# A change to a kernel

A Trainium2 kernel in raw Bass. Each change is traced through the code before it is run; then its result is given, and at the end why.

## The inputs

The reference program's inputs, by name, type and shape:

~~~text
x: float32 [128, 32, 512]
cond_128: float32 [128, 128]
fside_S_0: float32 [32]
L0_cond_W0: float32 [128, 128]
L0_cond_b0: float32 [128]
L0_cond_W1: float32 [128, 128]
L0_cond_b1: float32 [128]
L0_cond_W2: float32 [128, 8]
L0_cond_b2: float32 [8]
L0_cond_weight: float32 [8, 32, 32, 1]
L0_cond_bias_k: float32 [8, 32]
L0_attn_Wq: float32 [512, 512]
L0_attn_Wk: float32 [512, 128]
L0_attn_Wv: float32 [512, 128]
L0_attn_Wo: float32 [512, 512]
L0_cond2_weight: float32 [32, 8, 9]
L0_cond2_c_weight: float32 [32, 128]
L0_ffn_base_W: float32 [512, 512]
L0_ffn_base_b: float32 [512]
L0_ffn_router_W: float32 [15, 512]
L0_ffn_router_b: float32 [15]
L0_ffn_A: float32 [8, 16, 512]
L0_ffn_B: float32 [8, 512, 16]
L0_ffn_expert_map: int32 [15]
~~~

## The kernel

This version passes the check below. Parts that the changes do not touch are left out, as marked.

~~~python
from contextlib import ExitStack
import numpy as np
import concourse.bass as bass
from concourse import mybir
F32 = mybir.dt.float32
F32R = mybir.dt.float32r
BF16 = mybir.dt.bfloat16
I32 = mybir.dt.int32
ALU = mybir.AluOpType
ACT = mybir.ActivationFunctionType
AX = mybir.AxisListType
P = 128
B = 128
S = 32
D = 512
NB = P // S
G = B // NB
HD = 16
HALF = HD // 2
NKV = 8
NQ = 4
HK = NKV // 2
KC = D // P
PH = 4
TAPS = 9
PAD = 4
SHIFTS = 3
CG = 8
NE = 8
RANK = 16
NR = 2 * NE - 1
NAR = 144
BASE6 = 3 * P
LORA_SCALE = 2.0
NCOND = 8
MASKED = -1e30
C_ID = 0
C_CAUSAL = C_ID + P
C_KV = C_CAUSAL + S
C_SEQ = C_KV + HK
C_COS = C_SEQ + NB
C_SIN = C_COS + HD
C_E = C_SIN + HD
C_N = C_E + NE
def constants():
# ... lines 46 to 54 left out
    c[:, C_COS:C_SIN] = np.tile(np.cos(angle), 2)
# ... lines 56 to 58 left out
def live(u):
    return not isinstance(u, int) or 0 <= u < G
def peeled(t, n):
    return isinstance(t, int) and t == n
def wait(eng, sem, count):
    if not isinstance(count, int) or count > 0:
        eng.wait_ge(sem, count)
def build(nc, x, cond, fside, cW0, cb0, cW1, cb1, cW2, cb2, cweight, cbias, Wq, Wk, Wv, Wo,
          convw, convc, baseW, baseb, routerW, routerb, loraA, loraB, emap, const, out):
    with ExitStack() as ctx:
        def sb(name, shape, dt=F32):
            return ctx.enter_context(nc.sbuf_tensor(name, shape, dt))
        def sem(name):
            return ctx.enter_context(nc.semaphore(name))
# ... lines 73 to 76 left out
        query16 = sb("query16", [P, P], BF16)
        causal16 = sb("causal16", [P, D], BF16)
        wqkv_hi = sb("wqkv_hi", [P, KC, D + 2 * P], F32R)
        wqkv_lo = sb("wqkv_lo", [P, KC, D + 2 * P], F32R)
        wo_hi = sb("wo_hi", [P, NQ, D], F32R)
        wo_lo = sb("wo_lo", [P, NQ, D], F32R)
        ffn_hi = sb("ffn_hi", [P, PH, D + NAR], F32R)
        ffn_lo = sb("ffn_lo", [P, PH, D + NAR], F32R)
        base_hi, ar_hi = ffn_hi[:, :, 0:D], ffn_hi[:, :, D:D + NAR]
        base_lo, ar_lo = ffn_lo[:, :, 0:D], ffn_lo[:, :, D:D + NAR]
        lora_hi = sb("lora_hi", [P, D], F32R)
        lora_lo = sb("lora_lo", [P, D], F32R)
        mixw = sb("mixw", [P, G, NB, S])
        mixb = sb("mixb", [P, B * S])
        scratch = sb("scratch", [P, B * S])
# ... lines 92 to 151 left out
        xm = sb("xm", [P, D])
# ... lines 153 to 160 left out
        vS = sb("vS", [P, P])
        vB = sb("vB", [P, NB, 2, HK * HD])
        mx = sb("mx", [P, NB * NKV])
        sm = sb("sm", [P, NB * NKV])
        rz = sb("rz", [P, NB * NKV])
        oT_hi = sb("oT_hi", [P, NQ, NB, S], F32R)
        oT_lo = sb("oT_lo", [P, NQ, NB, S], F32R)
        x1p = sb("x1p", [P, PH, P + 2])
        x1 = x1p[:, :, 1:P + 1]
        xc = scratch[0:SHIFTS * S, 0:NB * PH * P].rearrange("p (q n) -> p q n", n=P)
        z_hi = sb("z_hi", [P, PH, P], F32R)
        z_lo = sb("z_lo", [P, PH, P], F32R)
        arS = sb("arS", [P, NAR])
        lg = sb("lg", [P, NR])
        ex = sb("ex", [P, NR])
        exZ = sb("exZ", [P, 1])
        exR = sb("exR", [P, 1])
        top = sb("top", [P, 1])
        top2 = sb("top2", [P, 8])
        rest = sb("rest", [P, NR])
        sel = sb("sel", [P, NR])
        selE = sb("selE", [P, NE, NR])
        we = sb("we", [P, NE])
        hw = sb("hw", [P, NE, RANK])
        hwT_hi = sb("hwT_hi", [P, P], F32R)
        hwT_lo = sb("hwT_lo", [P, P], F32R)
        mixb_dram = nc.dram_tensor("mixb_dram", [B, S], F32, kind="Internal").ap()
        v_dram = nc.dram_tensor("v_dram", [P, P], F32, kind="Internal").ap()
        x1_dram = nc.dram_tensor("x1_dram", [NB * PH, CG * PH, P + 2], F32, kind="Internal").ap()
        mixw_dram = nc.dram_tensor("mixw_dram", [B, S, S], F32, kind="Internal").ap()
        bank = [ctx.enter_context(nc.psum_tensor(f"bank{i}", [P, 512], F32)) for i in range(0)]
        ps = ctx.enter_context(nc.psum_tensor("ps", [P, 8, 512], F32))
        names = ("const cond cc fside cW0 cW1 cW2 cb0 cb1 cb2 cbias cw cwL wq0 wq1 wq2 wq3 wkv wo base A B R convw basebB "
                 "routerbB emap").split()
        ld = {n: sem("ld_" + n) for n in names}
        cT_ps, cT_sb, cc_ps, cc_sb = sem("cT_ps"), sem("cT_sb"), sem("cc_ps"), sem("cc_sb")
        mixb_in2, wq_lo_pool, pads_sb, q_ps = sem("mixb_in2"), sem("wq_lo_pool"), sem("pads_sb"), sem("q_ps")
        h1_ps, h1_sb, h2_ps, h2_sb = sem("h1_ps"), sem("h1_sb"), sem("h2_ps"), sem("h2_sb")
        lg_ps, aM, aE, aZ, att_sb = sem("lg_ps"), sem("aM"), sem("aE"), sem("aZ"), sem("att_sb")
# ... lines 200 to 203 left out
        warm_sb, aggw_ps, aggw_act, aggw_dve = sem("warm_sb"), sem("aggw_ps"), sem("aggw_act"), sem("aggw_dve")
        mixw_zero, mixw_out1, mixw_out, mixw0_sb = sem("mixw_zero"), sem("mixw_out1"), sem("mixw_out"), sem("mixw0_sb")
        mixw_in2, mixw_in = sem("mixw_in2"), sem("mixw_in")
        cwB_sb, cwR_ps, attE0, weighed_sb, mix0_sb = sem("cwB_sb"), sem("cwR_ps"), sem("attE0"), sem("weighed_sb"), sem("mix0_sb")
# ... lines 208 to 213 left out
        xm_in, xr_in, out_st = sem("xm_in"), sem("xr_in"), sem("out_st")
        x1_out, xc_in, zT_ps, x1pad_sb, cvZ_sb = sem("x1_out"), sem("xc_in"), sem("zT_ps"), sem("x1pad_sb"), sem("cvZ_sb")
        y_ps, ys_sb, y_hi_sb, y_lo_sb = sem("y_ps"), sem("ys_sb"), sem("y_hi_sb"), sem("y_lo_sb")
        qkv_ps, rope_t, qk_sb = sem("qkv_ps"), sem("rope_t"), sem("qk_sb")
        vS_sb, v_out, vB_in = sem("vS_sb"), sem("v_out"), sem("vB_in")
        qT_ps, kT_ps, qT_sb, kT_sb = sem("qT_ps"), sem("kT_ps"), sem("qT_sb"), sem("kT_sb")
        s_ps, mx_sb, sx_sb, p_sb = sem("s_ps"), sem("mx_sb"), sem("sx_sb"), sem("p_sb")
        sm_sb, rz_sb, pn0_sb, pn_sb = sem("sm_sb"), sem("rz_sb"), sem("pn0_sb"), sem("pn_sb")
        pT_ps, pT_sb, o_ps = sem("pT_ps"), sem("pT_sb"), sem("o_ps")
        oT_hi_sb, oT_lo_sb = sem("oT_hi_sb"), sem("oT_lo_sb")
        wo_ps, x1_sb, x1b_sb, x1c_sb = sem("wo_ps"), sem("x1_sb"), sem("x1b_sb"), sem("x1c_sb")
        z_ps, zs_sb, z_hi_sb, z_lo_sb = sem("z_ps"), sem("zs_sb"), sem("z_hi_sb"), sem("z_lo_sb")
        convW_sb, fsideR_sb = sem("convW_sb"), sem("fsideR_sb")
        ar_ps, ar_sb, lg_sb, top_sb = sem("ar_ps"), sem("ar_sb"), sem("lg_sb"), sem("top_sb")
        ex_sb, top2_sb, rest_sb, sel_sb, selE_sb = sem("ex_sb"), sem("top2_sb"), sem("rest_sb"), sem("sel_sb"), sem("selE_sb")
        we_sb, hw_sb, hwT_ps, hwT_hi_sb, hwT_lo_sb = sem("we_sb"), sem("hw_sb"), sem("hwT_ps"), sem("hwT_hi_sb"), sem("hwT_lo_sb")
        ffn_ps, last_sb, out_sb = sem("ffn_ps"), sem("last_sb"), sem("out_sb")
        x_g = x.rearrange("(g b) s d -> g (b s) d", b=NB)
        out_g = out.rearrange("(g b) s d -> g (b s) d", b=NB)
        def group(ap, u):
            return ap[bass.ds(u, 1), :, :].rearrange("a p n -> (a p) n")
        def load_mixw(eng, lo, hi, done):
            for b in range(NB):
                eng.dma_start(mixw[S * b:S * (b + 1), lo:hi, b, :],
                              mixw_dram.rearrange("(g b) i o -> b i g o", b=NB)[b, :, lo:hi, :]).then_inc(done, 16)
        def iterate(eng, steps):
            for t in range(-1, 4):
                steps(t)
            with eng.Fori(4, G - 1) as t:
                steps(t)
            for t in range(G - 1, G + 2):
                steps(t)
        def z_transposed():
            return ps[:, 7, :].rearrange("p (q j o) -> p j q o", j=PH, o=CG)
        block = ctx.enter_context(nc.Block())
        @block.sync
        def _(sp):
# ... lines 251 to 259 left out
            sp.wait_ge(ld["cb1"], 16)
            sp.dma_start(xm[:, :], group(x_g, 0)).then_inc(xm_in, 16)
            for c in range(KC):
                sp.dma_start(rawq[:, c, :], Wq[c * P:(c + 1) * P, :]).then_inc(ld[f"wq{c}"], 16)
# ... lines 264 to 266 left out
                sp.dma_start(rawB[:, j, :, :], loraB.rearrange("e (p j) r -> j p e r", j=PH)[j]).then_inc(ld["B"], 16)
            sp.dma_start(rawA, loraA.rearrange("e r l -> (e r) l")).then_inc(ld["A"], 16)
            sp.dma_start(rawR[0:NR, :], routerW).then_inc(ld["R"], 16)
            sp.wait_ge(aggb_sb, 1)
            sp.dma_start(mixb_dram, aggb[:, :]).then_inc(aggb_dram, 16)
            for k in range(NKV):
                sp.dma_start(rawo[HD * k:HD * (k + 1), :, :],
                             Wo.rearrange("(k g d) n -> k d g n", k=NKV, g=NQ)[k]).then_inc(ld["wo"], 16)
            mixb_row = mixb_dram.rearrange("b s -> (b s)")
            sp.wait_ge(y_ps, 1)
            sp.dma_start(xm[:, :], group(x_g, 1)).then_inc(xm_in, 16)
            sp.wait_ge(aggb_dram, 16)
            sp.dma_start(mixb[:, P:4 * P], mixb_row[P:4 * P].partition_broadcast(P)).then_inc(mixb_in, 16)
            def load_values(u):
                sp.wait_ge(vS_sb, u + 1)
                sp.dma_start(v_dram.rearrange("(m b) c -> b m c", b=NB), vS[:, :]).then_inc(v_out, 16)
                sp.wait_ge(v_out, 16 * (u + 1))
                for k in range(HK):
                    sp.dma_start(vB[S * k:S * (k + 1), :, :, HD * k:HD * (k + 1)].rearrange("m b h d -> m (b h) d"),
                                 v_dram.rearrange("(m b) (h k d) -> k m (b h) d", b=NB, h=2, d=HD)[k]).then_inc(vB_in, 16)
            sp.wait_ge(pads_sb, 1)
            load_values(0)
            sp.dma_start(xr[:, :], group(x_g, 0)).then_inc(xr_in, 16)
            sp.dma_start(rawbase, baseW.rearrange("(p j) l -> p j l", j=PH)).then_inc(ld["base"], 16)
            sp.wait_ge(mixw_zero, 1)
            sp.wait_ge(aggw_act, 1)
            sp.wait_ge(aggw_dve, 1)
            sp.dma_start(mixw_dram[4 * NB:B, :, :], aggS[4 * NB:B, :, :]).then_inc(mixw_out, 16)
            sp.wait_ge(mixw_out, 16)
            load_mixw(sp, 4, G, mixw_in)
            sp.dma_start(mixb[:, 4 * P:], mixb_row[4 * P:].partition_broadcast(P)).then_inc(mixb_in2, 16)
            def steps(t):
                if live(t + 2):
                    sp.wait_ge(y_ps, t + 2)
                    sp.dma_start(xm[:, :], group(x_g, t + 2)).then_inc(xm_in, 16)
                if live(t - 1):
                    sp.wait_ge(x1_out, 16 * t)
                    for s in range(SHIFTS):
                        sp.dma_start(xc[S * s:S * (s + 1), :, :],
                                     x1_dram[:, :, s:s + P].rearrange("q r n -> r q n")).then_inc(xc_in, 16)
                if live(t + 1):
                    load_values(t + 1)
                if live(t - 2):
                    sp.wait_ge(out_sb, t - 1)
                    sp.dma_start(group(out_g, t - 2), outS).then_inc(out_st, 16)
                if live(t):
                    sp.wait_ge(x1_sb, t + 1)
                    sp.dma_start(x1_dram.rearrange("q (i j) n -> (q i) j n", j=PH), x1p[:, :, :]).then_inc(x1_out, 16)
                if live(t) and live(t + 1):
                    sp.dma_start(xr[:, :], group(x_g, t + 1)).then_inc(xr_in, 16)
            for t in range(0, 4):
                steps(t)
            with sp.Fori(4, G - 2) as t:
                steps(t)
            for t in range(G - 2, G + 2):
                steps(t)
            sp.wait_ge(out_st, 16 * G)
        @block.tensor
        def _(pe):
            mm = nc.tensor.matmul
            def product(dst, left, right):
                n = 0
                for c in range(len(left)):
                    (lh, ll), (rh, rl) = left[c], right[c]
                    for a, b in ((lh, rh), (lh, rl), (ll, rh)):
                        last = mm(dst, a, b, start=(n == 0), stop=(n == 3 * len(left) - 1))
                        n += 1
                return last
# ... lines 335 to 338 left out
            pe.wait_ge(ld["cW0"], 16)
            mm(ps[:, 1, 0:P], cW0S[:, :], condT[:, :], start=True, stop=True).then_inc(h1_ps, 1)
            pe.wait_ge(ld["cW1"], 16)
            pe.wait_ge(h1_sb, 1)
            mm(ps[:, 1, 0:P], cW1S[:, :], h1[:, :], start=True, stop=True).then_inc(h2_ps, 1)
            pe.wait_ge(cwB_sb, 1)
            for h in range(2):
# ... lines 346 to 350 left out
            mm(ps[:, 1, 0:NCOND], h2r, cW2S[:, :], start=True, stop=True)
            mm(ps[:, 1, NCOND:2 * NCOND], h2[:, :], cW2S[:, :], start=True, stop=True).then_inc(lg_ps, 1)
            pe.wait_ge(ld["cc"], 16)
            nc.tensor.transpose(ps[:, 3, 0:S], ccS[:, :], cst[0:S, C_ID:C_ID + S]).then_inc(cc_ps, 1)
# ... lines 355 to 357 left out
            pe.wait_ge(ld["cbias"], 16)
            mm(ps[:, 2, 0:S], attT[:, :], cbiasS[:, :], start=True, stop=True).then_inc(aggb_ps, 1)
            pe.wait_ge(biasR_sb, 1)
            pe.wait_ge(ones_sb, 1)
            mm(ps[:, 3, 0:P], ones8, biasR, start=True, stop=True).then_inc(mixb0_ps, 1)
            def mixing_weights():
                pe.wait_ge(cwI_sb, 1)
                for h in range(2):
                    mm(ps[:, 6 + h, :], attT[:, :], cwI[:, S // 2 * h:S // 2 * (h + 1), :].rearrange("k i o -> k (i o)"),
                       start=True, stop=True).then_inc(aggw_ps, 1)
            def keep_warm(products):
                for _ in range(products):
                    mm(ps[:, 0, :], query16[0:S, :], causal16[0:S, :], start=True, stop=True)
            def prepare_base(phases):
                pe.wait_ge(ld["base"], 16)
                for j in phases:
                    if j >= 2:
                        pe.wait_ge(base_lo_sb, j - 1)
                    for jo in range(PH):
                        last = nc.tensor.transpose(ps[:, 6 + j % 2, jo * P:(jo + 1) * P],
                                                   rawbase[:, jo, :].rearrange("o (p j) -> o j p", j=PH)[:, j, :],
                                                   ident)
                    last.then_inc(baseT_ps, 1)
# ... lines 381 to 393 left out
            def prepare_conv():
                pe.wait_ge(cvR_sb, 1)
                for j in range(PH):
                    nc.tensor.transpose(ps[0:SHIFTS * S, 3, j * S:(j + 1) * S],
                                        cvR[:, j, :, :, :].rearrange("o s i a -> o (s i a)"),
                                        cst[0:S, C_ID:C_ID + S])
                pe.wait_ge(fsideR_sb, 1)
                pe.wait_ge(ones_sb, 1)
                mm(ps[:, 3, P:P + B], ccT[:, :, :, :].rearrange("p g j o -> p (g j o)"), condT[:, :], start=True, stop=False)
                mm(ps[:, 3, P:P + B], fsideR[:, :, :, :].rearrange("p g j o -> p (g j o)"), ones8[0:1, :], start=False, stop=True
                   ).then_inc(cv_ps, 1)
            def prepare_lora():
                pe.wait_ge(ld["B"], 16 * PH)
                for j in range(PH):
                    last = nc.tensor.transpose(ps[:, 6, j * P:(j + 1) * P],
                                               rawB[:, j, :, :].rearrange("p e r -> p (e r)"), ident)
                last.then_inc(loraT_ps, 1)
            def mix(u):
                pe.wait_ge(xm_in, 16 * (u + 1))
                wait(pe, out_sb, u - 3)
                for c in range(KC):
                    last = mm(ps[:, 2, c * P:(c + 1) * P], xm[:, c * P:(c + 1) * P],
                              mixw[:, bass.ds(u, 1), :, :].rearrange("p a b o -> p (a b o)"),
                              start=True, stop=True)
                last.then_inc(y_ps, 1)
            def queries(u):
                if live(u - 1):
                    pe.wait_ge(sx_sb, 2 * (u - 1) + 1)
                pe.wait_ge(y_hi_sb, u + 1)
                pe.wait_ge(y_lo_sb, u + 1)
                y = [(y_hi[:, c * P:(c + 1) * P], y_lo[:, c * P:(c + 1) * P]) for c in range(KC)]
                if peeled(u, 0):
                    pe.wait_ge(wqkv_hi_sb, KC)
                    pe.wait_ge(wqkv_lo_sb, 2)
                    pe.wait_ge(wq_lo_pool, 2)
                product(ps[:, 0, :], y, [(wqkv_hi[:, c, 0:D], wqkv_lo[:, c, 0:D]) for c in range(KC)]
                        ).then_inc(q_ps, 1)
            def keys_values(u):
                if live(u - 1):
                    pe.wait_ge(sx_sb, 2 * u)
                y = [(y_hi[:, c * P:(c + 1) * P], y_lo[:, c * P:(c + 1) * P]) for c in range(KC)]
                if peeled(u, 0):
                    pe.wait_ge(wqkv_hi_sb, KC + 1)
                    pe.wait_ge(wq_lo_pool, 3)
                product(ps[:, 1, 0:2 * P], y,
                        [(wqkv_hi[:, c, D:D + 2 * P], wqkv_lo[:, c, D:D + 2 * P]) for c in range(KC)]
                        ).then_inc(qkv_ps, 1)
            def lora(u):
                pe.wait_ge(hwT_hi_sb, u + 1)
                pe.wait_ge(hwT_lo_sb, u + 1)
                for n, (a, b) in enumerate(((hwT_hi, lora_hi), (hwT_hi, lora_lo), (hwT_lo, lora_hi))):
                    mm(ps[:, 6, 0:BASE6], a[:, :], b[:, 0:BASE6], start=False, stop=(n == 2))
                    last = mm(ps[:, 2, 0:P], a[:, :], b[:, BASE6:D], start=(n == 0), stop=(n == 2))
                last.then_inc(ffn_ps, 1)
            def project(u):
                pe.wait_ge(oT_hi_sb, u + 1)
                pe.wait_ge(oT_lo_sb, u + 1)
                o = [tuple(w[:, g, :, :].rearrange("p b q -> p (b q)") for w in (oT_hi, oT_lo)) for g in range(NQ)]
                product(ps[:, 3, :], o, [(wo_hi[:, g, :], wo_lo[:, g, :]) for g in range(NQ)]).then_inc(wo_ps, 1)
            def transpose_qk(t):
                pe.wait_ge(qk_sb, t + 1)
                if live(t - 2):
                    pe.wait_ge(zs_sb, t - 1)
                nc.tensor.transpose(ps[:, 5, 0:P], qk[:, D:D + P], ident).then_inc(kT_ps, 1)
                for g in range(NQ):
                    last = nc.tensor.transpose(ps[:, 4, g * P:(g + 1) * P], qk[:, g * P:(g + 1) * P], ident)
                last.then_inc(qT_ps, 1)
            def feed_forward(u):
                pe.wait_ge(z_hi_sb, u + 1)
                pe.wait_ge(z_lo_sb, u + 1)
                terms = [(a[:, j, :], b[:, j, :]) for j in range(PH)
                         for a, b in ((z_hi, ffn_hi), (z_hi, ffn_lo), (z_lo, ffn_hi))]
                for n, (a, b) in enumerate(terms):
                    last = mm(ps[:, 7, 0:P + NAR], a, b[:, BASE6:D + NAR], start=(n == 0), stop=(n == len(terms) - 1))
                last.then_inc(ar_ps, 1)
                if peeled(u, 0):
                    pe.wait_ge(lora_lo_sb, 1)
                wait(pe, out_sb, u)
                for n, (a, b) in enumerate(terms):
                    mm(ps[:, 6, 0:BASE6], a, b[:, 0:BASE6], start=(n == 0), stop=False)
            def scores(t):
                pe.wait_ge(vS_sb, t + 1)
                pe.wait_ge(qT_sb, t + 1)
                pe.wait_ge(kT_sb, t + 1)
                for h in range(2):
                    rows = slice(h * P // 2, h * P // 2 + S)
                    mm(ps[:, h, :], query16[rows, :], causal16[rows, :], start=True, stop=False)
                for b in range(NB):
                    for h in range(2):
# ... lines 483 to 487 left out
            def conv(u):
                pe.wait_ge(xc_in, 16 * SHIFTS * (u + 1))
                for g in range(S // CG):
                    last = mm(ps[S * g:S * (g + 1), 5, :], convW[:, g, :, :].rearrange("p j o -> p (j o)"),
                              xc.rearrange("p (b g) n -> p g b n", g=S // CG)[:, g, :, :],
                              start=True, stop=True)
                last.then_inc(z_ps, 1)
            def transpose_z(u):
                pe.wait_ge(zs_sb, u + 1)
                for b in range(NB):
                    last = nc.tensor.transpose(ps[:, 7, b * P:(b + 1) * P], zs[:, b * P:(b + 1) * P], ident)
                last.then_inc(zT_ps, 1)
            def transpose_p(t):
                pe.wait_ge(pn0_sb, t + 1)
                pe.wait_ge(pn_sb, t + 1)
                if live(t + 1):
                    pe.wait_ge(ys_sb, t + 2)
                wait(pe, x1_sb, t)
                for b in range(NB):
                    for h in range(2):
                        n = 2 * b + h
                        bank, at = ((2, n), (3, n - 2), (3, n - 2), (5, n - 6))[b]
                        last = nc.tensor.transpose(ps[:, bank, at * P:(at + 1) * P],
                                                   pr[:, (NB * h + b) * P:(NB * h + b + 1) * P], ident)
                    if b != 1:
                        last.then_inc(pT_ps, 1)
            def values(t):
                pe.wait_ge(vB_in, 16 * HK * (t + 1))
                for b in range(NB):
                    if b != 2:
                        pe.wait_ge(pT_sb, 3 * t + (1, 2, 2, 3)[b])
                    for h in range(2):
                        last = mm(ps[P // 2 * h:P // 2 * (h + 1), 4, b * P:(b + 1) * P], vB[:, b, h, :], prT[:, 2 * b + h, :],
                                  start=True, stop=True)
                last.then_inc(o_ps, 1)
            def transpose_hw(u):
                pe.wait_ge(hw_sb, u + 1)
                nc.tensor.transpose(ps[:, 7, 0:P], hw[:, :, :].rearrange("p e r -> p (e r)"), ident).then_inc(hwT_ps, 1)
            def steps(t):
                if live(t):
                    transpose_qk(t)
                if peeled(t, 2):
                    pe.wait_ge(base_lo_sb, PH)
                if live(t - 2):
                    transpose_z(t - 2)
                if peeled(t, -1):
                    pe.wait_ge(mixw0_sb, 1)
                    pe.wait_ge(aggb_sb, 1)
                if peeled(t, 3):
                    pe.wait_ge(mixw_in, 16 * NB)
                if peeled(t, 0):
                    pe.wait_ge(mixw_in2, 16 * NB)
                if live(t + 1):
                    mix(t + 1)
                if peeled(t, -1):
                    mixing_weights()
                if peeled(t, 2):
                    prepare_lora()
                if live(t):
                    scores(t)
                if peeled(t, 1):
                    pe.wait_ge(prep_sb, 1)
                    prepare_base((0, 1))
                if live(t - 2):
                    feed_forward(t - 2)
                if live(t + 1):
                    queries(t + 1)
                    keys_values(t + 1)
                if peeled(t, -1):
                    prepare_conv()
                    prepare_ar()
                if peeled(t, 0):
                    pe.wait_ge(convW_sb, 1)
                if live(t):
                    transpose_p(t)
                if peeled(t, G - 1):
                    values(t)
                if live(t - 2):
                    transpose_hw(t - 2)
                if live(t) and not peeled(t, G - 1):
                    values(t)
                if peeled(t, G):
                    lora(t - 2)
                    keep_warm(28)
                if live(t - 1):
                    conv(t - 1)
                if peeled(t, 1):
                    prepare_base((2, 3))
                if live(t - 2) and not peeled(t, G):
                    lora(t - 2)
                if peeled(t, 0):
                    pe.wait_ge(wo_hi_sb, NQ)
                    pe.wait_ge(wo_lo_sb, NQ)
                if live(t):
                    project(t)
            iterate(pe, steps)
        @block.scalar
        def _(act):
            act.dma_start(cW1S[:, :], cW1).then_inc(ld["cW1"], 16)
            act.dma_start(cb1S[:, :], cb1.rearrange("(p a) -> p a", a=1)).then_inc(ld["cb1"], 16)
            act.dma_start(cW2S[:, :], cW2).then_inc(ld["cW2"], 16)
            act.dma_start(cb2B[:, :], cb2.partition_broadcast(P)).then_inc(ld["cb2"], 16)
            act.dma_start(cwL, cweight.rearrange("(h k) o i a -> (k o) h (i a)", h=2)).then_inc(ld["cwL"], 16)
            act.dma_start(cwS[:, :, :], cweight.rearrange("k o i a -> k o (i a)")).then_inc(ld["cw"], 16)
            def copy(dst, src):
                return nc.scalar.activation(dst, src, ACT.Copy)
# ... lines 594 to 611 left out
            def prepare_kv():
                act.wait_ge(ld["wkv"], 32)
                copy(wqkv_hi[:, :, D:D + 2 * P], rawkv).then_inc(wqkv_hi_sb, 1)
            def keep_mixing_weights():
                act.wait_ge(aggw_ps, 1)
                copy(aggS[:, 0:S // 2, :].rearrange("p i o -> p (i o)"), ps[:, 6, :]).then_inc(aggw_act, 1)
                act.wait_ge(aggw_act, 1)
                act.wait_ge(aggw_dve, 1)
                act.dma_start(mixw_dram[NB:4 * NB, :, :], aggS[NB:4 * NB, :, :]).then_inc(mixw_out1, 16)
                act.wait_ge(mixw_zero, 1)
                act.wait_ge(mixw_out1, 16)
                load_mixw(act, 1, 4, mixw_in2)
            def prepare_wo(heads):
                act.wait_ge(ld["wo"], 16 * NKV)
                for g in heads:
                    copy(wo_hi[:, g, :].rearrange("p (j n) -> p j n", j=PH),
                         rawo[:, g, :].rearrange("p (n j) -> p j n", j=PH)).then_inc(wo_hi_sb, 1)
            def prepare_base(phases):
                for j in phases:
                    act.wait_ge(baseT_ps, j + 1)
                    copy(base_hi[:, j, :], ps[:, 6 + j % 2, :]).then_inc(base_hi_sb, 1)
            def prepare_lora():
                act.wait_ge(loraT_ps, 1)
                copy(lora_hi[:, :], ps[:, 6, :]).then_inc(lora_hi_sb, 1)
            def prepare_ar():
                for h in range(2):
                    act.wait_ge(arT_ps, h + 1)
                    act.wait_ge(pads_sb, 1)
                    copy(ar_hi[:, 2 * h:2 * h + 2, 0:P + NR],
                         ps[:, 6 + h, :].rearrange("p (c n) -> p c n", c=2)[:, :, 0:P + NR]).then_inc(ar_hi_sb, 1)
            def exponentials(t, h):
                act.wait_ge(sx_sb, 2 * t + 1 + h)
                nc.scalar.activation(pr[:, D * h:D * (h + 1)], sx[:, D * h:D * (h + 1)], ACT.Exp, scale=HD ** -0.5).then_inc(p_sb, 1)
            def next_y_hi(u):
                act.wait_ge(ys_sb, u + 1)
                copy(y_hi[:, :], ys[:, :]).then_inc(y_hi_sb, 1)
            def steps(t):
                if peeled(t, 0):
                    prepare_wo((0, 1))
                if live(t):
                    act.wait_ge(qT_ps, t + 1)
                    copy(qT, ps[:, 4, :].rearrange("p (g b q) -> p b g q", g=NQ, b=NB)).then_inc(qT_sb, 1)
                if live(t - 2):
                    act.wait_ge(zT_ps, t - 1)
                    copy(z_hi[:, :, :].rearrange("p j (q o) -> p j q o", o=CG), z_transposed()).then_inc(z_hi_sb, 1)
                if live(t + 1):
                    next_y_hi(t + 1)
                if peeled(t, -1):
                    prepare_kv()
                    keep_mixing_weights()
                if peeled(t, 2):
                    prepare_lora()
                if live(t):
                    exponentials(t, 0)
                if live(t - 2):
                    act.wait_ge(ar_ps, t - 1)
                    copy(arS[:, :], ps[:, 7, P:P + NAR]).then_inc(ar_sb, 1)
                if live(t):
                    exponentials(t, 1)
                if live(t - 2):
                    act.wait_ge(top_sb, t - 1)
                    nc.scalar.activation(ex[:, :], lg[:, :], ACT.Exp, bias=top[:, :], accum_out=exZ[:, :]).then_inc(ex_sb, 1)
                if peeled(t, 0):
                    prepare_ar()
                    prepare_wo((2, 3))
                if peeled(t, 1):
                    prepare_base((0, 1))
                if live(t):
                    for n, (bank, lo, hi) in enumerate(((2, 0, 2), (3, 2, 6), (5, 6, 8))):
                        act.wait_ge(pT_ps, 3 * t + 1 + n)
                        copy(prT[:, lo:hi, :].rearrange("p k n -> p (k n)"), ps[:, bank, 0:(hi - lo) * P]).then_inc(pT_sb, 1)
                if live(t - 2):
                    act.wait_ge(hwT_ps, t - 1)
                    copy(hwT_hi[:, :], ps[:, 7, 0:P]).then_inc(hwT_hi_sb, 1)
                if live(t):
                    act.wait_ge(o_ps, t + 1)
                    copy(oT_hi[:, :, :, :], ps[:, 4, :].rearrange("p (b g q) -> p g b q", b=NB, g=NQ)).then_inc(oT_hi_sb, 1)
                if live(t + 1):
                    act.wait_ge(rope_t, 2 * (t + 2))
                    copy(vS[:, :], ps[:, 1, P:2 * P]).then_inc(vS_sb, 1)
                if peeled(t, 1):
                    prepare_base((2, 3))
            iterate(act, steps)
        @block.gpsimd
        def _(pool):
# ... lines 697 to 699 left out
            nc.gpsimd.memset(ones8, 1.0).then_inc(ones_sb, 1)
            pool.dma_start(emapB[:, :], emap.partition_broadcast(P)).then_inc(ld["emap"], 16)
            pool.dma_start(routerbB[:, :], routerb.partition_broadcast(P)).then_inc(ld["routerbB"], 16)
            pool.dma_start(basebB[:, :], baseb.partition_broadcast(P)).then_inc(ld["basebB"], 16)
            nc.gpsimd.memset(zero[:, :], 0.0)
            nc.gpsimd.memset(vB[:, :, :, :], 0.0)
# ... lines 706 to 720 left out
            def prepare_wo(heads):
                for g in heads:
                    pool.wait_ge(wo_hi_sb, g + 1)
                    nc.gpsimd.tensor_tensor(wo_lo[:, g, :].rearrange("p (j n) -> p j n", j=PH),
                                            rawo[:, g, :].rearrange("p (n j) -> p j n", j=PH),
                                            wo_hi[:, g, :].rearrange("p (j n) -> p j n", j=PH).bitcast(F32),
                                            ALU.subtract).then_inc(wo_lo_sb, 1)
            def first_half(t):
                p3 = pr[:, 0:D].rearrange("p (h m) -> p h m", m=S)
                pool.wait_ge(rz_sb, 2 * t + 1)
                nc.gpsimd.tensor_tensor(p3, p3, rz[:, 0:16].unsqueeze(2).broadcast_to([P, 16, S]), ALU.mult).then_inc(pn0_sb, 1)
            def steps(t):
                if peeled(t, 0):
                    prepare_wo((0, 1))
                if live(t + 1) and not peeled(t, -1):
                    pool.wait_ge(y_hi_sb, t + 2)
                    nc.gpsimd.tensor_tensor(y_lo[:, :], ys[:, :], y_hi[:, :].bitcast(F32),
                                            ALU.subtract).then_inc(y_lo_sb, 1)
                if live(t):
                    first_half(t)
                if peeled(t, 0):
                    prepare_wo((2, 3))
                if live(t + 1) and not peeled(t, -1):
                    pool.wait_ge(rope_t, 2 * (t + 2))
                    nc.gpsimd.tensor_tensor(qk[:, :], t1, t2[:, :], ALU.add).then_inc(qk_sb, 1)
                if live(t - 1):
                    wait(pool, out_sb, t - 1)
                    pool.wait_ge(x1c_sb, t)
                    if peeled(t, 1):
                        pool.wait_ge(pads_sb, 1)
                    nc.gpsimd.tensor_tensor(x1b, x1c, zero[:, :].unsqueeze(2).broadcast_to([P, PH, P]), ALU.add).then_inc(x1b_sb, 1)
                if live(t):
                    pool.wait_ge(x1_sb, t + 1)
                    pool.wait_ge(ld["basebB"], 16)
                    wait(pool, x1b_sb, t)
                    nc.gpsimd.tensor_tensor(x1c, x1, basebB[:, :].rearrange("p (n j) -> p j n", j=PH),
                                            ALU.add).then_inc(x1c_sb, 1)
            iterate(pool, steps)
        @block.vector
        def _(dve):
            v = nc.vector
            def minus(dst, value, hi):
                return v.tensor_tensor(dst, value, hi.bitcast(F32), ALU.subtract)
# ... lines 764 to 775 left out
            v.tensor_copy(ccT[:, :, :, :], ps[:, 3, 0:S].rearrange("p (g o) -> p g o", o=CG).unsqueeze(2)
                          .broadcast_to([P, S // CG, PH, CG])).then_inc(cc_sb, 1)
            dve.wait_ge(lg_ps, 1)
            dve.wait_ge(ld["cb2"], 16)
            v.tensor_tensor(att2[:, :, :], ps[:, 1, 0:2 * NCOND].rearrange("p (a k) -> p a k", a=2),
                            cb2B[:, :].unsqueeze(1).broadcast_to([P, 2, NCOND]), ALU.add).then_inc(aZ, 1)
            dve.wait_ge(aZ, 1)
            v.tensor_reduce(attM2[:, :], att2[:, :, :], AX.X, ALU.max, negate=True).then_inc(aM, 1)
            dve.wait_ge(attE0, 1)
            dve.wait_ge(cwR_ps, 1)
# ... lines 786 to 805 left out
            dve.wait_ge(mixb0_ps, 1)
            v.tensor_copy(mixb[:, 0:P], ps[:, 3, 0:P]).then_inc(mixb0_sb, 1)
            def prepare_q(c):
                dve.wait_ge(ld[f"wq{c}"], 16)
                dve.wait_ge(wqkv_hi_sb, c + 1)
                minus(wqkv_lo[:, c, 0:D].rearrange("p (g k d) -> p g k d", g=NQ, k=NKV),
                      rawq[:, c, :].rearrange("p (k g d) -> p g k d", k=NKV, g=NQ),
                      wqkv_hi[:, c, 0:D].rearrange("p (g k d) -> p g k d", g=NQ, k=NKV)).then_inc(wqkv_lo_sb, 1)
            def first_y_lo():
                dve.wait_ge(y_hi_sb, 1)
                minus(y_lo[:, :], ys[:, :], y_hi[:, :]).then_inc(y_lo_sb, 1)
            def keep_mixing_weights():
                dve.wait_ge(aggw_ps, 2)
                v.tensor_copy(aggS[:, S // 2:S, :].rearrange("p i o -> p (i o)"), ps[:, 7, :]).then_inc(aggw_dve, 1)
            def order_taps():
# ... lines 821 to 830 left out
                v.tensor_copy(fsideR[:, :, :, :], fsideS[:, :].rearrange("a (g o) -> a g o", o=CG).unsqueeze(2)
                              .broadcast_to([1, S // CG, PH, CG])).then_inc(fsideR_sb, 1)
            def prepare_conv():
                dve.wait_ge(cv_ps, 1)
                v.tensor_copy(biasT[:, :], ps[:, 3, P:P + B])
                v.tensor_copy(convW[:, :, :, :], ps[0:SHIFTS * S, 3, 0:PH * S].rearrange("p (j g o) -> p g j o", j=PH, o=CG)
                              ).then_inc(convW_sb, 1)
            def prepare_base(phases):
                for j in phases:
                    dve.wait_ge(base_hi_sb, j + 1)
                    minus(base_lo[:, j, :], ps[:, 6 + j % 2, :], base_hi[:, j, :]).then_inc(base_lo_sb, 1)
            def prepare_experts():
                dve.wait_ge(ld["emap"], 16)
                v.tensor_copy(emapF[:, :], emapB[:, :]).then_inc(emapF_sb, 1)
                dve.wait_ge(emapF_sb, 1)
                v.tensor_tensor(selE[:, :, :], emapF[:, :].unsqueeze(1).broadcast_to([P, NE, NR]),
                                cst[:, C_E:C_E + NE].unsqueeze(2).broadcast_to([P, NE, NR]), ALU.is_equal).then_inc(emapF_sb, 1)
                dve.wait_ge(emapF_sb, 2)
                v.tensor_scalar(expert[:, :, :], selE[:, :, :], LORA_SCALE, None, ALU.mult).then_inc(emapF_sb, 1)
            def prepare_lora():
                dve.wait_ge(lora_hi_sb, 1)
                minus(lora_lo[:, :], ps[:, 6, :], lora_hi[:, :]).then_inc(lora_lo_sb, 1)
            def prepare_ar():
                for h in range(2):
                    dve.wait_ge(ar_hi_sb, h + 1)
                    last = minus(ar_lo[:, 2 * h:2 * h + 2, 0:P + NR],
                                 ps[:, 6 + h, :].rearrange("p (c n) -> p c n", c=2)[:, :, 0:P + NR],
                                 ar_hi[:, 2 * h:2 * h + 2, 0:P + NR])
                last.then_inc(prep_sb, 1)
                dve.wait_ge(ld["routerbB"], 16)
            def route(u):
                dve.wait_ge(ar_sb, u + 1)
                v.tensor_tensor(lg[:, :], arS[:, P:P + NR], routerbB[:, :], ALU.add).then_inc(lg_sb, 1)
                dve.wait_ge(lg_sb, u + 1)
                v.tensor_reduce(top[:, :], lg[:, :], AX.X, ALU.max, negate=True).then_inc(top_sb, 1)
            def route2(u):
                dve.wait_ge(x1b_sb, u + 1)
                dve.wait_ge(ex_sb, u + 1)
                v.tensor_tensor(x1b[:, 3, :], ps[:, 7, 0:P], x1b[:, 3, :], ALU.add).then_inc(last_sb, 1)
                v.max(top2[:, :], ex[:, :]).then_inc(top2_sb, 1)
                dve.wait_ge(top2_sb, u + 1)
# ... lines 872 to 884 left out
            def rope(t, n, ready, at, width):
                dve.wait_ge(ready, t + 1)
                wait(dve, qk_sb, t)
                h = width // HD
                src, a, b = (w.rearrange("p (h d) -> p h d", d=HD) for w in
                             (ps[:, n, 0:width], t1[:, at:at + width], t2[:, at:at + width]))
                v.tensor_tensor(a, src, cst[:, C_COS:C_SIN].unsqueeze(1).broadcast_to([P, h, HD]), ALU.mult)
                for to, of in ((0, HALF), (HALF, 0)):
                    last = v.tensor_tensor(b[:, :, to:to + HALF], src[:, :, of:of + HALF],
                                           cst[:, C_SIN + to:C_SIN + to + HALF].unsqueeze(1).broadcast_to([P, h, HALF]),
                                           ALU.mult)
                last.then_inc(rope_t, 1)
            def keys(t):
                dve.wait_ge(kT_ps, t + 1)
                v.tensor_tensor(kT,
                                ps[:, 5, 0:P].rearrange("p (b m) -> p b m", m=S).unsqueeze(2).broadcast_to([P, NB, HK, S]),
                                kvmask.unsqueeze(1).unsqueeze(3).broadcast_to([P, NB, HK, S]), ALU.mult).then_inc(kT_sb, 1)
            def softmax(t):
                for h in range(2):
                    dve.wait_ge(s_ps, 2 * t + 1 + h)
                    s3 = ps[:, h, :].rearrange("p (h m) -> p h m", m=S)
                    m = mx[:, 16 * h:16 * h + 16]
                    v.tensor_reduce(m, s3, AX.X, ALU.max).then_inc(mx_sb, 1)
                    dve.wait_ge(mx_sb, 2 * t + 1 + h)
                    v.tensor_tensor(sx[:, D * h:D * h + D].rearrange("p (h m) -> p h m", m=S), s3,
                                    m.unsqueeze(2).broadcast_to([P, 16, S]), ALU.subtract).then_inc(sx_sb, 1)
            def normalize(t):
                for h in range(2):
                    p3 = pr[:, D * h:D * (h + 1)].rearrange("p (h m) -> p h m", m=S)
                    m = slice(16 * h, 16 * h + 16)
                    dve.wait_ge(p_sb, 2 * t + 1 + h)
                    v.tensor_reduce(sm[:, m], p3, AX.X, ALU.add).then_inc(sm_sb, 1)
                    dve.wait_ge(sm_sb, 2 * t + 1 + h)
                    v.reciprocal(rz[:, m], sm[:, m]).then_inc(rz_sb, 1)
                    if h == 0:
                        continue
                    dve.wait_ge(rz_sb, 2 * t + 1 + h)
                    v.tensor_tensor(p3, p3, rz[:, m].unsqueeze(2).broadcast_to([P, 16, S]), ALU.mult).then_inc(pn_sb, 1)
            def next_y(u):
                dve.wait_ge(y_ps, u + 1)
                v.tensor_tensor(ys[:, :].rearrange("p (c n) -> p c n", c=KC), ps[:, 2, :].rearrange("p (c n) -> p c n", c=KC),
                                mixb[:, bass.ds(u * P, P)].unsqueeze(1).broadcast_to([P, KC, P]),
                                ALU.add).then_inc(ys_sb, 1)
            def low_oT(t):
                dve.wait_ge(oT_hi_sb, t + 1)
                minus(oT_lo[:, :, :, :], ps[:, 4, :].rearrange("p (b g q) -> p g b q", b=NB, g=NQ),
                      oT_hi[:, :, :, :]).then_inc(oT_lo_sb, 1)
            def conv_bias(t):
                dve.wait_ge(z_ps, t)
                v.tensor_tensor(zs.rearrange("p (b n) -> p b n", b=NB), ps[:, 5, :].rearrange("p (b n) -> p b n", b=NB),
                                biasT[:, bass.ds((t - 1) * NB, NB)].unsqueeze(2).broadcast_to([P, NB, P]),
                                ALU.add).then_inc(zs_sb, 1)
            def output(t):
                dve.wait_ge(ffn_ps, t - 1)
                wait(dve, out_st, 16 * (t - 2))
                out3 = outS.rearrange("p (n j) -> p j n", j=PH)
                v.tensor_tensor(out3[:, 0:3, :], ps[:, 6, 0:BASE6].rearrange("p (j n) -> p j n", j=3), x1b[:, 0:3, :], ALU.add)
                v.tensor_tensor(out3[:, 3, :], ps[:, 2, 0:P], x1b[:, 3, :], ALU.add).then_inc(out_sb, 1)
            def steps(t):
                if live(t):
                    keys(t)
                if live(t - 1):
                    dve.wait_ge(wo_ps, t)
                    dve.wait_ge(xr_in, 16 * t)
                    wait(dve, x1c_sb, t - 1)
                    wait(dve, x1_out, 16 * (t - 1))
                    v.tensor_tensor(x1, ps[:, 3, :].rearrange("p (j n) -> p j n", j=PH),
                                    xr[:, :].rearrange("p (n j) -> p j n", j=PH), ALU.add).then_inc(x1_sb, 1)
                if live(t - 2):
                    dve.wait_ge(z_hi_sb, t - 1)
                    minus(z_lo[:, :, :].rearrange("p j (q o) -> p j q o", o=CG), z_transposed(),
                          z_hi[:, :, :].rearrange("p j (q o) -> p j q o", o=CG)).then_inc(z_lo_sb, 1)
                if peeled(t, -1):
                    prepare_q(0)
                    dve.wait_ge(mixb0_sb, 1)
                if peeled(t, 3):
                    dve.wait_ge(mixb_in2, 16)
                if peeled(t, 0):
                    dve.wait_ge(mixb_in, 16)
# ... lines 964 to 990 left out
                if live(t - 2):
                    dve.wait_ge(hwT_hi_sb, t - 1)
                    minus(hwT_lo[:, :], ps[:, 7, 0:P], hwT_hi[:, :]).then_inc(hwT_lo_sb, 1)
                if live(t + 1) and not peeled(t, -1):
                    rope(t + 1, 1, qkv_ps, D, P)
# ... lines 996 to 1006 left out
_INS = ["x", "cond_128", "fside_S_0", "L0_cond_W0", "L0_cond_b0", "L0_cond_W1", "L0_cond_b1", "L0_cond_W2",
# ... lines 1008 to 1010 left out
def kernel(**inputs):
# ... lines 1012 to 1018 left out
    for name, a in arrays.items():
        args.append(nc.dram_tensor(name, a.shape, mybir.dt.from_np(a.dtype), kind="ExternalInput").ap())
    out = nc.dram_tensor("out", (B, S, D), F32, kind="ExternalOutput").ap()
# ... lines 1022 to 1025 left out
~~~

## The check

Each version is built for the chip and then run in the instruction-level simulator with its race detector on. The run must end, and the outputs must be finite and agree with the reference within bounds. A version can fail by a data race, a semaphore race, a deadlock, NaN or inf, wrong values, a read of memory that it has not written, or a refusal by the build. The simulator fills memory that was never written with NaN and refuses most reads of bytes that still belong to an earlier tile.

## Change 1, to the kernel above

~~~diff
--- before.py
+++ after.py
@@ -167,7 +167,8 @@
         oT_lo = sb("oT_lo", [P, NQ, NB, S], F32R)
         x1p = sb("x1p", [P, PH, P + 2])
         x1 = x1p[:, :, 1:P + 1]
-        xc = scratch[0:SHIFTS * S, 0:NB * PH * P].rearrange("p (q n) -> p q n", n=P)
+        xcF = scratch[0:SHIFTS * S, 0:NB * PH * (P + 2)]
+        xc = xcF.rearrange("p (q n) -> p q n", n=P + 2)[:, :, 0:P]
         z_hi = sb("z_hi", [P, PH, P], F32R)
         z_lo = sb("z_lo", [P, PH, P], F32R)
         arS = sb("arS", [P, NAR])
@@ -186,7 +187,7 @@
         hwT_lo = sb("hwT_lo", [P, P], F32R)
         mixb_dram = nc.dram_tensor("mixb_dram", [B, S], F32, kind="Internal").ap()
         v_dram = nc.dram_tensor("v_dram", [P, P], F32, kind="Internal").ap()
-        x1_dram = nc.dram_tensor("x1_dram", [NB * PH, CG * PH, P + 2], F32, kind="Internal").ap()
+        x1_dram = nc.dram_tensor("x1_dram", [CG * PH, NB * PH, P + 2], F32, kind="Internal").ap()
         mixw_dram = nc.dram_tensor("mixw_dram", [B, S, S], F32, kind="Internal").ap()
         bank = [ctx.enter_context(nc.psum_tensor(f"bank{i}", [P, 512], F32)) for i in range(0)]
         ps = ctx.enter_context(nc.psum_tensor("ps", [P, 8, 512], F32))
@@ -227,7 +228,7 @@
         ar_ps, ar_sb, lg_sb, top_sb = sem("ar_ps"), sem("ar_sb"), sem("lg_sb"), sem("top_sb")
         ex_sb, top2_sb, rest_sb, sel_sb, selE_sb = sem("ex_sb"), sem("top2_sb"), sem("rest_sb"), sem("sel_sb"), sem("selE_sb")
         we_sb, hw_sb, hwT_ps, hwT_hi_sb, hwT_lo_sb = sem("we_sb"), sem("hw_sb"), sem("hwT_ps"), sem("hwT_hi_sb"), sem("hwT_lo_sb")
-        ffn_ps, last_sb, out_sb = sem("ffn_ps"), sem("last_sb"), sem("out_sb")
+        ffn_ps, last_ps, last_sb, out_sb = sem("ffn_ps"), sem("last_ps"), sem("last_sb"), sem("out_sb")
         x_g = x.rearrange("(g b) s d -> g (b s) d", b=NB)
         out_g = out.rearrange("(g b) s d -> g (b s) d", b=NB)
         def group(ap, u):
@@ -273,6 +274,7 @@
                 sp.dma_start(rawo[HD * k:HD * (k + 1), :, :],
                              Wo.rearrange("(k g d) n -> k d g n", k=NKV, g=NQ)[k]).then_inc(ld["wo"], 16)
             mixb_row = mixb_dram.rearrange("b s -> (b s)")
+            x1_row = NB * PH * (P + 2) - 2
             sp.wait_ge(y_ps, 1)
             sp.dma_start(xm[:, :], group(x_g, 1)).then_inc(xm_in, 16)
             sp.wait_ge(aggb_dram, 16)
@@ -287,31 +289,36 @@
             sp.wait_ge(pads_sb, 1)
             load_values(0)
             sp.dma_start(xr[:, :], group(x_g, 0)).then_inc(xr_in, 16)
+            sp.wait_ge(y_ps, 2)
+            sp.dma_start(xm[:, :], group(x_g, 2)).then_inc(xm_in, 16)
             sp.dma_start(rawbase, baseW.rearrange("(p j) l -> p j l", j=PH)).then_inc(ld["base"], 16)
             sp.wait_ge(mixw_zero, 1)
             sp.wait_ge(aggw_act, 1)
             sp.wait_ge(aggw_dve, 1)
             sp.dma_start(mixw_dram[4 * NB:B, :, :], aggS[4 * NB:B, :, :]).then_inc(mixw_out, 16)
-            sp.wait_ge(mixw_out, 16)
-            load_mixw(sp, 4, G, mixw_in)
-            sp.dma_start(mixb[:, 4 * P:], mixb_row[4 * P:].partition_broadcast(P)).then_inc(mixb_in2, 16)
+            def late_mixing():
+                sp.wait_ge(mixw_out, 16)
+                load_mixw(sp, 4, G, mixw_in)
+                sp.dma_start(mixb[:, 4 * P:], mixb_row[4 * P:].partition_broadcast(P)).then_inc(mixb_in2, 16)
             def steps(t):
-                if live(t + 2):
+                if live(t + 2) and not peeled(t, 0):
                     sp.wait_ge(y_ps, t + 2)
                     sp.dma_start(xm[:, :], group(x_g, t + 2)).then_inc(xm_in, 16)
                 if live(t - 1):
                     sp.wait_ge(x1_out, 16 * t)
                     for s in range(SHIFTS):
-                        sp.dma_start(xc[S * s:S * (s + 1), :, :],
-                                     x1_dram[:, :, s:s + P].rearrange("q r n -> r q n")).then_inc(xc_in, 16)
+                        sp.dma_start(xcF[S * s:S * (s + 1), 0:x1_row],
+                                     x1_dram.rearrange("r q n -> r (q n)")[:, s:s + x1_row]).then_inc(xc_in, 16)
                 if live(t + 1):
                     load_values(t + 1)
+                if peeled(t, 0):
+                    late_mixing()
                 if live(t - 2):
                     sp.wait_ge(out_sb, t - 1)
                     sp.dma_start(group(out_g, t - 2), outS).then_inc(out_st, 16)
                 if live(t):
                     sp.wait_ge(x1_sb, t + 1)
-                    sp.dma_start(x1_dram.rearrange("q (i j) n -> (q i) j n", j=PH), x1p[:, :, :]).then_inc(x1_out, 16)
+                    sp.dma_start(x1_dram.rearrange("r q n -> q r n"), x1p[:, :, :]).then_inc(x1_out, 16)
                 if live(t) and live(t + 1):
                     sp.dma_start(xr[:, :], group(x_g, t + 1)).then_inc(xr_in, 16)
             for t in range(0, 4):
@@ -367,7 +374,7 @@
                        start=True, stop=True).then_inc(aggw_ps, 1)
             def keep_warm(products):
                 for _ in range(products):
-                    mm(ps[:, 0, :], query16[0:S, :], causal16[0:S, :], start=True, stop=True)
+                    mm(ps[:, 0, :], wo_hi[:, 0, 0:P], wo_hi[:, 1, :], start=True, stop=True)
             def prepare_base(phases):
                 pe.wait_ge(ld["base"], 16)
                 for j in phases:
@@ -441,10 +448,13 @@
             def lora(u):
                 pe.wait_ge(hwT_hi_sb, u + 1)
                 pe.wait_ge(hwT_lo_sb, u + 1)
-                for n, (a, b) in enumerate(((hwT_hi, lora_hi), (hwT_hi, lora_lo), (hwT_lo, lora_hi))):
-                    mm(ps[:, 6, 0:BASE6], a[:, :], b[:, 0:BASE6], start=False, stop=(n == 2))
+                terms = ((hwT_hi, lora_hi), (hwT_hi, lora_lo), (hwT_lo, lora_hi))
+                for n, (a, b) in enumerate(terms):
+                    last = mm(ps[:, 6, 0:BASE6], a[:, :], b[:, 0:BASE6], start=False, stop=(n == 2))
+                last.then_inc(ffn_ps, 1)
+                for n, (a, b) in enumerate(terms):
                     last = mm(ps[:, 2, 0:P], a[:, :], b[:, BASE6:D], start=(n == 0), stop=(n == 2))
-                last.then_inc(ffn_ps, 1)
+                last.then_inc(last_ps, 1)
             def project(u):
                 pe.wait_ge(oT_hi_sb, u + 1)
                 pe.wait_ge(oT_lo_sb, u + 1)
@@ -460,10 +470,10 @@
                 last.then_inc(qT_ps, 1)
             def feed_forward(u):
                 pe.wait_ge(z_hi_sb, u + 1)
-                pe.wait_ge(z_lo_sb, u + 1)
-                terms = [(a[:, j, :], b[:, j, :]) for j in range(PH)
-                         for a, b in ((z_hi, ffn_hi), (z_hi, ffn_lo), (z_lo, ffn_hi))]
+                terms = [(a[:, j, :], b[:, j, :]) for a, b in ((z_hi, ffn_hi), (z_hi, ffn_lo), (z_lo, ffn_hi)) for j in range(PH)]
                 for n, (a, b) in enumerate(terms):
+                    if n == 2 * PH:
+                        pe.wait_ge(z_lo_sb, u + 1)
                     last = mm(ps[:, 7, 0:P + NAR], a, b[:, BASE6:D + NAR], start=(n == 0), stop=(n == len(terms) - 1))
                 last.then_inc(ar_ps, 1)
                 if peeled(u, 0):
@@ -530,6 +540,8 @@
                     pe.wait_ge(base_lo_sb, PH)
                 if live(t - 2):
                     transpose_z(t - 2)
+                if peeled(t, G + 1):
+                    keep_warm(3)
                 if peeled(t, -1):
                     pe.wait_ge(mixw0_sb, 1)
                     pe.wait_ge(aggb_sb, 1)
@@ -562,15 +574,21 @@
                     transpose_p(t)
                 if peeled(t, G - 1):
                     values(t)
+                if peeled(t, G):
+                    pe.wait_ge(sx_sb, 2 * G)
+                    keep_warm(4)
                 if live(t - 2):
                     transpose_hw(t - 2)
                 if live(t) and not peeled(t, G - 1):
                     values(t)
+                if peeled(t, G) or peeled(t, G + 1):
+                    keep_warm(3)
                 if peeled(t, G):
                     lora(t - 2)
-                    keep_warm(28)
                 if live(t - 1):
                     conv(t - 1)
+                if peeled(t, G):
+                    keep_warm(3)
                 if peeled(t, 1):
                     prepare_base((2, 3))
                 if live(t - 2) and not peeled(t, G):
@@ -939,6 +957,7 @@
                 wait(dve, out_st, 16 * (t - 2))
                 out3 = outS.rearrange("p (n j) -> p j n", j=PH)
                 v.tensor_tensor(out3[:, 0:3, :], ps[:, 6, 0:BASE6].rearrange("p (j n) -> p j n", j=3), x1b[:, 0:3, :], ALU.add)
+                dve.wait_ge(last_ps, t - 1)
                 v.tensor_tensor(out3[:, 3, :], ps[:, 2, 0:P], x1b[:, 3, :], ALU.add).then_inc(out_sb, 1)
             def steps(t):
                 if live(t):
~~~

### Trace

1. Diff in order.
 - `xcF`/`xc`: view of `scratch`, partitions 0..95, row pitch 130 instead of 128; columns 0..2079 instead of 0..2047.
 - `x1_dram`: now [32, 16, 130], was [16, 32, 130].
 - New semaphore `last_ps`.
 - New constant `x1_row` = 16*130-2 = 2078.
 - SP: `xm` load of group 2 moved before the `rawbase` load; `late_mixing()` moved into `steps(0)`; three `xc` loads and the `x1_dram` store reshaped.
 - `keep_warm`: operands now `wo_hi`, output still bank 0.
 - `lora`: bank 6 products, then `ffn_ps`; bank 2 products, then `last_ps`.
 - `feed_forward`: terms reordered, the `z_lo_sb` wait moved to n == 8; banks 7 and 6.
 - PE `steps`: `keep_warm` placed at t = G and G+1, with one wait on `sx_sb`.
 - DVE `output`: `last_ps` wait before the second add.

2. Does the new DRAM layout give `conv` the same values? The store pairs `x1_dram.rearrange("r q n -> q r n")`, [16, 32, 130], with `x1p`, [128, 4, 130]. Flat order puts partition p = 8q+i, phase j at r = 4i+j, as before. The load puts at `xcF[32s+r, 130q+n]` the DRAM element 130q+n+s of row r. With n <= 127 and s <= 2, n+s <= 129 stays in block q. The last element used is 15*130+127 = 2077, inside 2078; the last source element is 2+2077 = 2079, inside 2080. `conv` sees [96, 16, 128] through `xc`, so the values match.

3. Do unequal shapes in one DMA build? Both hold 66560 elements. The printed `v_dram` store likewise pairs [4, 32, 128] with [128, 128], which shows flat pairing is accepted there. Dim 0 of the SBUF side is still the partitions, as the Trainium skill's DMA page requires.

4. Can the store of x1_dram for group t overtake reads for t-1? It waits `x1_sb` >= t+1, which follows `wo_ps` t+1 from `project(t)`. PE reaches that after `conv(t-1)`, which waits `xc_in` >= 48t. For t = 1 that is 48, all three loads of group 0. Ordered.

5. Columns 2048..2077 of `scratch` are newly written on partitions 0..95. Whether another view (`rawbase`, `zs`, `outS`, `t1`) starts at 2048 is decided in lines 92 to 151, left out. No claim is made.

6. SP order: could `sp.wait_ge(y_ps, 2)` stall for ever? `y_ps` 2 comes from `mix(1)` in PE `steps(0)`, needing `xm_in` 32 (issued after `y_ps` 1) and `mixw_in2` 64. The latter is loaded by ACT after `aggw_act`, `aggw_dve`, `mixw_zero` and `mixw_out1`, none of which is an SP increment in the printed lines. `ld["base"]` is first waited for at PE t = 1, and `mixw_in` at t = 3, both after the new issue points. The `xm` load for t = 0 is skipped in `steps`, so counts remain 16 per group. `prepare_ar` is partly left out; its A and R loads are issued earlier. No cycle appears.

7. `keep_warm`: `wo_hi[:, 0, 0:P]` by `wo_hi[:, 1, :]` is a float32r pair, K = 128, 128 by 512, one bank. PE waited `wo_hi_sb` >= NQ at t = 0. Bank 0 was last read by the DVE softmax of group 31, first half, finished at `sx_sb` 63; `pe.wait_ge(sx_sb, 2 * G)` wants 64 before the first call. The later calls follow it on PE.

8. `lora` split: does DVE read bank 6 while PE still writes it? `ffn_ps` rides on the last bank 6 product, and matmuls complete in program order by the Trainium skill's TensorE page. PE then writes bank 2, a different bank, while DVE reads bank 6. The second add has `dve.wait_ge(last_ps, t - 1)`; for t = 2 it is 1, for t = 33 it is 32. Increments total 32. Reuse of bank 2 by `mix(t+1)` waits `out_sb` t-2, covering the previous step's output.

9. `feed_forward`: which accesses did the early `z_lo_sb` wait order? The old code waited `z_hi_sb` and `z_lo_sb` before any product. The new order is j0..3 of (z_hi, ffn_hi), j0..3 of (z_hi, ffn_lo), then (z_lo, ffn_hi) from n = 8. The operand `z_lo` is first read at n = 8, after `pe.wait_ge(z_lo_sb, u + 1)`, so the operand itself is covered.

10. The destination is another matter. At n = 0 the line `mm(ps[:, 7, 0:P + NAR], ...)` with start=True writes bank 7, columns 0..271. Who still reads bank 7? `z_transposed()` is `ps[:, 7, :]`. ACT copies it into `z_hi` and increments `z_hi_sb`. DVE runs `dve.wait_ge(z_hi_sb, t - 1)` and then `minus(z_lo..., z_transposed(), z_hi...)`, reading all 512 columns of bank 7, and only on completion increments `z_lo_sb`. Thus ACT's read is ordered before the first product, while DVE's read starts on the very same semaphore value that releases PE.

11. Does another wait between `transpose_z(u)` and n = 0 imply DVE's read has finished? Take t = G+1 = 33, u = 31. PE: `transpose_z(31)` increments `zT_ps` to 32, `keep_warm(3)` writes bank 0 with no wait; mix, scores and the rest need live(33) or live(34), both false. Next is `feed_forward(31)`: `z_hi_sb` >= 32, then n = 0 writes bank 7. DVE at t = 33: `z_hi_sb` >= 32, then the read of bank 7. Nothing orders these. The eight products before n = 8 all write the bank DVE is reading.

12. Middle trip, t = 10, u = 8: PE passes `mix(11)` (`xm_in` 192, `out_sb` 8) and `scores(10)`. The printed waits there are `vS_sb` 11, `qT_sb` 11 and `kT_sb` 11; DVE's `keys(10)` precedes its z_lo subtraction, so `kT_sb` does not cover it either. Part of `scores` is left out, but step 11 does not run it, so the finding does not rest on it.

13. What does the overlap do? The Trainium skill's PSUM page says a TensorE write and a VectorE read of one bank and quadrant at once raise a collision. Here even the bytes are shared (columns 0..271, all 128 partitions), so it is an unordered write after read as well as a bank conflict. `z_lo` could take router products in place of transposed z, with finite but wrong results, but the detector meets the missing order first.

14. Weighing: layout, SP order, warm-up products and the `lora` split close on printed lines; the extra 32 columns of `scratch` stay undecided. The moved `z_lo_sb` wait leaves DVE's read of bank 7 unordered against the first eight products of `feed_forward`, with equal release conditions on both engines. The version is expected to fail by a data race on PSUM bank 7.

Verdict before the run: it fails with a data race (chance of passing: 4 in 100).

### Result

The version failed with a data race.

~~~text
PsumBankConflict: PSUM bank conflict (core 0): PE WRITE(ps) and the earlier DVE READ(ps) both use PSUM bank 7, partitions 0-31, and nothing orders them: the earlier instruction is DVE instruction #96 and engine PE is only synchronized with DVE instructions through #94.
Prior Instruction I-1781 : DVE TensorTensor wait:S[z_hi_sb]>=1 out=[dt.float32r@z_lo_set:[[512, 128], [1, 512]]] in=[dt.float32@ps_set+3584:[[4096, 128], [8, 4], [32, 16], [1, 8]], dt.float32@z_hi_set:[[512, 128], [1, 512]]] op=AluOpType.subtract  update:S[z_lo_sb]++1
Current Instruction I-591 :  PE Matmult wait:S[z_hi_sb]>=1 out=[dt.float32@ps_set+3584:[[4096, 128], [1, 272]]] in=[dt.float32r@ffn_hi_set+384:[[2624, 128], [1, 272]], dt.float32r@z_hi_set:[[512, 128], [1, 128]]] start_tensor_calc=True stop_tensor_calc=False tile_size=(128, 128) tile_position=(0, 0) 
~~~

## Trying a fix

Step 10 found it. The message shows it at u = 0: `z_hi_sb` >= 1 releases both the DVE subtract and the PE matmul, at offset 3584 = 7 * 512, bank 7. The repair needs `z_lo_sb` awaited before the first product; the new term order can stay.

~~~diff
--- before.py
+++ after.py
@@ -471,8 +471,7 @@
             def feed_forward(u):
                 pe.wait_ge(z_hi_sb, u + 1)
+                pe.wait_ge(z_lo_sb, u + 1)
                 terms = [(a[:, j, :], b[:, j, :]) for a, b in ((z_hi, ffn_hi), (z_hi, ffn_lo), (z_lo, ffn_hi)) for j in range(PH)]
                 for n, (a, b) in enumerate(terms):
-                    if n == 2 * PH:
-                        pe.wait_ge(z_lo_sb, u + 1)
                     last = mm(ps[:, 7, 0:P + NAR], a, b[:, BASE6:D + NAR], start=(n == 0), stop=(n == len(terms) - 1))
                 last.then_inc(ar_ps, 1)
~~~

DVE's `z_lo_sb` increment completes after its read of bank 7, so every product into that bank now follows it. The count u + 1 is unchanged, and DVE's subtraction waits only for `z_hi_sb`, so no cycle forms. The remaining risk is a fault that the first one hid: the split `last_ps` signal, the warm-up products at t = G and G + 1, or another view of the wider `scratch` columns. The printed lines order the first two. Chance of passing: 85 in 100.

The patched version passed the check.

The pass confirms that ordering DVE's read before the products closes the race, and shows no second fault in the simulator; the patched version was not run on a chip. The patch cures the fault. It gives up the overlap of the first eight router products with the `z_lo` subtraction, and keeps the rest of the change, the new nesting of `terms` included. That nesting was not tested alone.

## Why change 1 failed

The deciding rule, which the failing run's message applies and the Trainium skill's PSUM page supports, is that accesses by two engines to one bank and quadrant need an order. Before the change, the wait for `z_lo_sb` ahead of the loop guarded the bank as well as the operand `z_lo`.

A chip would be exposed too: the skill page gives `PSUM_COLLISION`, completion with status 1004 and wrong data for overlapping accesses, and overwritten columns could enter `z_lo` (not run).

The trace in hindsight. The forecast before the first run was right. Steps 10 and 11 hold and decided it; step 11 took t = 33, while the failing run stopped at group 0, which is t = 2, a trip that the trace did not follow, with the same mechanism. Recounted: eight products before the moved wait, columns 0..271, `x1_row` 2078, 66560 elements, `sx_sb` 63 and 64, `xm_in` 192. Steps 5, 6 and 12 touched left-out lines and said so. The patched version keeps the layout, `xcF`, `late_mixing`, `keep_warm` and `last_ps` changes and passes the check, so the doubt on the wider `scratch` view is settled for the simulator only.

To carry over. When a wait is moved later because its operand is first read later, list what else its increment proves finished, here a DVE read of the PSUM bank that the earlier matmuls overwrite. Check the destination's old readers as well as the operands.
